# A change to a kernel

A Trainium2 kernel in raw Bass. Each change is traced through the code before it is run; then its result is given, and at the end why.

## The inputs

From the reference program:

~~~python
kernel_name = 'mk_xattn_ffn_d4_seqx_r8_3784f4'
~~~

The reference program's inputs, by name, type and shape:

~~~text
x: float32 [8, 256, 128]
ctx_1024: float32 [8, 512, 128]
fside_BxS2_0: float32 [8, 512]
mask_Bx1xSxS2_ik0: int32 [8, 1, 256, 512]
mask_BxS2_bf1: bool [8, 512]
L0_ffn_router_w: float32 [16, 128]
L0_ffn_router_b: float32 [16]
L0_ffn_w1: float32 [512, 128]
L0_ffn_b1: float32 [512]
L0_ffn_w2: float32 [128, 512]
L0_ffn_b2: float32 [128]
L1_xattn_Wv: float32 [128, 128]
L1_xattn_Wk: float32 [128, 128]
L1_xattn_Wq: float32 [128, 128]
L1_xattn_Wo: float32 [128, 128]
L1_xattn_bo: float32 [128]
L1_ffn_norm1_w: float32 [128]
L1_ffn_w1: float32 [512, 128]
L1_ffn_act_scale: float32 [1]
L1_ffn_act_bias: float32 [1]
L1_ffn_norm2_w: float32 [512]
L1_ffn_w2: float32 [128, 512]
L2_xattn_Wq: float32 [1024, 128]
L2_xattn_Wkv: float32 [2048, 128]
L2_xattn_Wout: float32 [128, 1024]
L2_xattn_b_out: float32 [128]
L2_ffn_wqkv: float32 [2, 128, 1536]
L2_ffn_q_scale: float32 [2, 64]
L2_ffn_k_scale: float32 [2, 64]
L2_ffn_wo: float32 [2, 512, 128]
L2_ffn_ln_g: float32 [2, 128]
L2_ffn_ln_b: float32 [2, 128]
L2_ffn_w1: float32 [2, 128, 682]
L2_ffn_b1: float32 [2, 682]
L2_ffn_w2: float32 [2, 341, 128]
L2_ffn_b2: float32 [2, 128]
L3_xattn_wq: float32 [128, 128]
L3_xattn_bq: float32 [128]
L3_xattn_wk: float32 [128, 128]
L3_xattn_bk: float32 [128]
L3_xattn_wv: float32 [128, 128]
L3_xattn_bv: float32 [128]
L3_xattn_wo: float32 [128, 128]
L3_xattn_bo: float32 [128]
L3_ffn_clip_x: float32 [1]
L3_ffn_clip_down: float32 [1]
L3_ffn_w_gate: float32 [352, 128]
L3_ffn_w_up: float32 [352, 128]
L3_ffn_w_down: float32 [128, 352]
~~~

## The kernel

This version passes the check below. Parts that the changes do not touch are left out, as marked.

~~~python
import numpy as np
import concourse.bass as bass
from concourse import mybir
from contextlib import ExitStack
F32 = mybir.dt.float32
BF16 = mybir.dt.bfloat16
I32 = mybir.dt.int32
U8 = mybir.dt.uint8
ACT = mybir.ActivationFunctionType
ALU = mybir.AluOpType
AX = mybir.AxisListType
P = 128
B = 8
D = 128
S = 256
KV = 512
TPB = S // P
CPB = KV // P
# ... lines 19 to 21 left out
HEADS = 16
# ... lines 23 to 26 left out
        self.sem = ctx.enter_context(nc.semaphore(name))
        self.before = 0
    def after(self, n):
        return self.sem, n + self.before
# ... lines 31 to 37 left out
    def index(self, u, m):
        return (self.lead + u * self.per + m) % len(self.banks)
    def bank(self, u, m):
        return self.banks[self.index(u, m)]
# ... lines 42 to 44 left out
    def full(self, i, u, m):
        s, n = self.at(i, u, m)
        return self.filled[s].after(n + 1)
# ... lines 48 to 52 left out
    def drains(self, u, m):
        return self.drained[self.index(u, m)].sem
# ... lines 55 to 79 left out
        self.unit_copied = [sig("even_unit_copied"), sig("odd_unit_copied")]
        self.scores_ready = sig("scores_ready")
        self.max_ready = sig("max_ready")
        self.probs_ready = sig("probs_ready")
        self.turned = sig("turned")
        self.turned_copied = sig("turned_copied")
        self.pv_done = sig("pv_done")
        self.pv_copied = sig("pv_copied")
        self.sums_inverted = sig("sums_inverted")
        self.inv_step = sig("inv_step")
        self.inv_split = sig("inv_split")
# ... lines 91 to 94 left out
        self.passed = sig("passed")
# ... lines 96 to 101 left out
        self.unshifted = sig("unshifted")
        self.rotated = sig("rotated")
# ... lines 104 to 116 left out
        self.zeroed = sig("zeroed")
        self.h_moved = sig("h_moved")
# ... lines 119 to 162 left out
    at = at_bf = 0
# ... lines 164 to 203 left out
        self.halves = [range(w * tiles // 2, (w + 1) * tiles // 2) for w in range(2)]
# ... lines 205 to 238 left out
        sb = lambda name, shape, dt=F32: sbuf(m, ctx, f"{name}_l0x", shape, dt)
        norm = Norm(m, ctx, NT, "l0x", buffers=1)
        ctxT = sb("ctxT", [P, (B + 1) * KV])
        rows = sb("rows", [P, (B + 1) * CPB, D])
        xnT = sb("xnT", [P, (B + 2) * S])
        xs = [sb(f"xs{u}", [P, S]) for u in range(2)]
        nmax, sums, inv = sb("nmax", [P, 2, TPB]), sb("sums", [P, 2, TPB]), sb("inv", [P, 2, TPB])
        probs = [sb(f"probs{j}", [P, KV]) for j in range(TPB)]
        pT = [sb(f"pT{j}", [P, CPB, P]) for j in range(TPB)]
        TURNS = NT // 4
        ring = Ring([psum(m, ctx, f"ring{n}_l0x", [P, 512]) for n in range(2)], m.filled, m.drained, 0, lead=TURNS)
        first = lambda f: (0, 0, f - ring.lead)
        s_ps = [psum(m, ctx, f"s_ps{j}_l0x", [P, KV]) for j in range(TPB)]
        t_ps = [psum(m, ctx, f"t_ps{j}_l0x", [P, KV]) for j in range(TPB)]
# ... lines 253 to 316 left out
                def scores(i, u, j):
                    b = 2 * i + u
                    if j == 0:
                        pe.wait_ge(*m.h_moved.after(b + 1))
                    pe.matmul(s_ps[j][:], xs[u][:, j * P:(j + 1) * P], ctxT[:, bass.ds(b * KV, KV)], start=True, stop=True)\
                        .then_inc(m.scores_ready.sem, 1)
# ... lines 323 to 349 left out
def turn_all(m, pe, act, ring, first, src, dst, at0=0):
    for f in range(NT // 4):
        at = first(at0 + f)
# ... lines 353 to 361 left out
def l0_block_ffn(m):
    nc, d, x, k = m.nc, m.dram, m.x, m.consts
    NB, TOP, HC = 16, 4, 4
    LOW, CHOSEN = -3.0e38, 3.0e38
    T, BT = B * S, 512
    STEPS, TS = T // BT, BT // P
    with ExitStack() as ctx:
        sb = lambda name, shape, dt=F32: sbuf(m, ctx, f"{name}_l0f", shape, dt)
# ... lines 370 to 378 left out
        hT = sb("hT", [P, HC, T])
# ... lines 380 to 382 left out
        CHOICE = STEPS * HC
        SPREAD = CHOICE + 2
        ring = Ring([psum(m, ctx, f"ring{n}_l0f", [P, BT]) for n in range(4)], m.filled, m.drained, HC // 2, lead=TURNS + 1)
# ... lines 386 to 510 left out
def head_attention(m, tag, hd, wq, wk, wv, wo, bo, bq=None, bk=None, bv=None, mask=None, key_mask=None, key_bias=None):
    nc, d, x, k = m.nc, m.dram, m.x, m.consts
    small = hd == D // HEADS
    G = 4 if small else 2
    NG = HEADS // G
# ... lines 516 to 518 left out
    VF = 1 if small else CPB * VW // 512
    UNITS = HEADS * TPB
# ... lines 521 to 525 left out
    DEEP, RING = (4, 2) if small else (2, 4)
    LAST, SUMS, SPREAD = 0, 1, 2
    OUT = SPREAD + NG // 2
    Q = OUT + 1
    K = Q + (0 if small else HEADS * S // 512)
    V = K + (1 if small else 0)
    GROUP = V + VF
    PER = GROUP + NG - 1
    after = {LAST: 2, SUMS: 3, OUT: 13} if small else {LAST: 1, SUMS: 2, OUT: 9}
# ... lines 535 to 538 left out
    order = sorted(range(PER), key=lambda f: (after[f], f < GROUP, f))
    in_halves = lambda f: f == LAST or f >= GROUP
    steps = [[(f, 1) for f in order if in_halves(f) and after[f] == n - 1] + [(f, 0) for f in order if after[f] == n] for n in range(UNITS)]
    due = [[f for f in order if after[f] + in_halves(f) == n] for n in range(UNITS)]
    assert max(after[f] for f in range(Q, V)) < UNITS - DEEP and max(after[f] for f in range(GROUP)) < UNITS - 1
    with ExitStack() as ctx:
        norm = Norm(m, ctx, NT, tag, buffers=1)
        sb = lambda name, shape, dt=F32: sbuf(m, ctx, f"{name}_{tag}", shape, dt)
# ... lines 547 to 554 left out
        nmax = sb("nmax", [P, 2, UNITS])
        sums = sb("sums", [P, 2, TPB, HEADS])
        inv = sb("inv", [P, TPB * HEADS])
        inv_rest, nothing = sb("inv_rest", [P, TPB * HEADS]), sb("nothing", [P, TPB * HEADS])
        inv_parts = sb("inv_parts", [P, TPB, 3, HEADS], BF16)
        invT = sb("invT", [P, S], BF16)
        probs = [sb(f"probs{n}", [P, KV]) for n in range(2 * DEEP)]
        minus_s = [sb(f"minus_s{n}", [P, KV]) for n in range(2 * DEEP)]
        pT = [sb(f"pT{n}", [P, G, CPB, S]) for n in range(2)]
        o = [sb(f"o{u}", [P, NG, S]) for u in range(2)]
        padded, first_zeros, later_zeros, zeros = [], [], [], [o[1][:], xnT[:, B * S:], nothing[:], invT[:]]
        if small:
            PAIR = HEADS // 2
# ... lines 568 to 602 left out
        ring = Ring([psum(m, ctx, f"ring{n}_{tag}", [P, 512]) for n in range(RING)], m.filled, m.drained, PER,
                    lead=TURNS + (TURNS if small else 0) + GROUP - Q)
        T0 = 1 if small else 0
        s_ps = [psum(m, ctx, f"s_ps{n}_{tag}", [P, KV]) for n in range(DEEP)]
        t_ps = [psum(m, ctx, f"t_ps{n}_{tag}", [P, KV]) for n in range(2)]
# ... lines 608 to 611 left out
        turn = lambda i, u, f: (i, u, order.index(f))
        prepared = lambda f: first(0) if small and f == K else (0, 0, f - GROUP)
        last_turn = lambda i, u: (i - 1 + u, 1 - u)
        ahead = lambda i, u, n: (i, u, n) if n < UNITS else (i + u, 1 - u, n - UNITS)
# ... lines 616 to 625 left out
        with nc.Block() as block:
# ... lines 627 to 780 left out
                def drain(i, u, f, at, unused=False):
                    if unused and V <= f:
                        dve.wait_ge(*ring.full(*at))
                        dve.sem_inc(ring.drains(*at[1:]), 1)
                        return
                    if SPREAD <= f < OUT:
                        if f == SPREAD:
                            dve.wait_ge(*(ring.empty(*turn(i, u, LAST)) if i is not PAIRS else ring.empty(PAIRS, 0, LAST)))
                        dve.wait_ge(*ring.full(*at))
                        g = 2 * (f - SPREAD)
                        og = o[1 - u][:, g:g + 2, :].rearrange("p g t -> p (g t)")
                        dve.tensor_tensor(og, ring.bank(*at[1:])[:], og, ALU.mult).then_inc(ring.drains(*at[1:]), 1)
                    if f == OUT:
                        dve.wait_ge(*ring.full(*at))
                        rows = m.x_padded[:, bass.ds(TPB * (2 * i + u), TPB), :]
                        dve.tensor_tensor(rows, ring.bank(*at[1:])[:, 0:TPB * D].rearrange("p (t d) -> p t d", d=D), rows, ALU.add)\
                            .then_inc(ring.drains(*at[1:]), 1)
                    if V <= f < GROUP:
                        dve.wait_ge(*ring.full(*at))
                        if small:
                            to = v[1 - u][:].rearrange("p c (h w) -> p (c h) w", w=W)[:, :, 0:hd]
                            dve.tensor_copy(to, ring.bank(*at[1:])[:].rearrange("p (n e) -> p n e", e=hd)).then_inc(ring.drains(*at[1:]), 1)
                        else:
                            c, half = divmod(f - V, VW // 512)
                            dve.tensor_copy(v[1 - u][:, c, cols512(half)], ring.bank(*at[1:])[:]).then_inc(ring.drains(*at[1:]), 1)
# ... lines 806 to 856 left out
            def _(act):
                def drain(i, u, f, at, unused=False):
                    if unused and f < V:
                        act.wait_ge(*ring.full(*at))
                        act.sem_inc(ring.drains(*at[1:]), 1)
                        return
                    if in_halves(f):
                        act.wait_ge(*ring.full(*at))
                        to = o[1 - u][:, NG - 1, :] if f == LAST else o[u][:, f - GROUP, :]
                        act.activation(to, ring.bank(*at[1:])[:, 0:S], ACT.Copy).then_inc(ring.drains(*at[1:]), 1)
                    if f == SUMS:
                        act.wait_ge(*ring.full(*at))
                        act.activation(invT[0:3 * HEADS, :], ring.bank(*at[1:])[0:3 * HEADS, 0:S], ACT.Copy).then_inc(ring.drains(*at[1:]), 1)
                    if Q <= f < K:
                        act.wait_ge(*ring.full(*at))
                        h = 2 * (f - Q)
                        act.activation(q[1 - u][:, h:h + 2, :].rearrange("p h s -> p (h s)"), ring.bank(*at[1:])[:], ACT.Copy)\
                            .then_inc(ring.drains(*at[1:]), 1)
                    if K <= f < V:
                        act.wait_ge(*ring.full(*at))
                        to = k_all[:]
                        if bk is None:
                            act.activation(to, ring.bank(*at[1:])[:], ACT.Copy).then_inc(ring.drains(*at[1:]), 1)
                        else:
                            act.activation(to, ring.bank(*at[1:])[:], ACT.Identity, bias=bk_s[:, 0:1]).then_inc(ring.drains(*at[1:]), 1)
# ... lines 882 to 893 left out
                if small:
                    act.wait_ge(*m.ready_made.after(1))
                    for f in range(TURNS):
# ... lines 897 to 901 left out
                        else:
                            act.activation(q_all[:, cols512(f)], ring.bank(*at[1:])[:], ACT.Identity, bias=bq_s[:, 0:1],
                                           scale=hd ** -0.5).then_inc(ring.drains(*at[1:]), 1)
                for f in range(V if small else Q, GROUP):
                    drain(-1, 1, f, prepared(f))
                def exponential(i, u, n):
                    h, j = divmod(n, TPB)
                    act.wait_ge(*m.max_ready.after(UNITS * (2 * i + u) + n + 1))
                    act.activation(probs[n % (2 * DEEP)][:], minus_s[n % (2 * DEEP)][:], ACT.Exp, bias=nmax[:, u, n:n + 1], scale=-1.0,
                                   accum_out=sums[:, u, j, h:h + 1]).then_inc(m.probs_ready.sem, 1)
# ... lines 912 to 934 left out
            def _(pe):
# ... lines 936 to 1005 left out
                def scores(i, u, n):
                    h, j = divmod(n, TPB)
                    out = s_ps[n % DEEP][:]
                    if small and n == 0:
                        pe.wait_ge(*m.stacked[u].after(16 * NSTACK * (i + 1)))
                    pe.matmul(out, q[u][:, h, j * P:(j + 1) * P], kT[u][:, h // 2, :] if small else ctxT[u][:], start=True, stop=True)\
                        .then_inc(m.scores_ready.sem, 1)
# ... lines 1013 to 1092 left out
def pair_attention(m, tag, wq, wk, wv, wo, bo, bq=None, bk=None, bv=None, mask=None, mask_t=None, key_bias=None):
    nc, d, x, k = m.nc, m.dram, m.x, m.consts
    HD, PP = D // HEADS, HEADS // 2
    T = B * PP
    LEAD = 7
    NST, NV = 3, 2
# ... lines 1099 to 1105 left out
    XT, Q, K, V, MX, OT, ONT, OUT = range(8)
# ... lines 1107 to 1120 left out
    with ExitStack() as ctx:
        sb = lambda name, shape, dt=F32: sbuf(m, ctx, f"{name}_{tag}", shape, dt)
# ... lines 1123 to 1130 left out
        kT = [sb(f"kT{u}", [P, PP, KV], BF16) for u in range(NST)]
# ... lines 1132 to 1135 left out
        nmax = [sb(f"nmax{u}", [P, TPB, 2, 4]) for u in range(2)]
# ... lines 1137 to 1139 left out
        pT = [sb(f"pT{u}", [P, 2, CPB, S]) for u in range(4)]
# ... lines 1141 to 1154 left out
        s_ps = [psum(m, ctx, f"s_ps{n}_{tag}", [P, KV]) for n in range(2)]
# ... lines 1156 to 1177 left out
        with nc.Block() as block:
# ... lines 1179 to 1275 left out
            def _(pool):
# ... lines 1277 to 1306 left out
                def split_max(b, half):
# ... lines 1308 to 1313 left out
                    nothing = zero[:, 0:TPB * 8].rearrange("p (t w n) -> p t w n", t=TPB, w=2)
# ... lines 1315 to 1330 left out
                order = []
# ... lines 1332 to 1343 left out
            def _(dve):
# ... lines 1345 to 1352 left out
                def scale(b):
# ... lines 1354 to 1373 left out
                def normalise(b, j):
                    heads = misc[:].rearrange("p (h w) -> p h w", w=32)
                    dve.wait_ge(*is_filled(OT, b, j))
                    dve.reciprocal(inv[:, j, :], heads[:, :, HD]).then_inc(m.sums_inverted.sem, 1)
                    dve.wait_ge(*m.sums_inverted.after(TPB * b + j + 1))
                    dve.tensor_tensor(on[:, j, :].rearrange("p (h e) -> p h e", e=HD), heads[:, :, 0:HD],
                                      inv[:, j, :].unsqueeze(2).to_broadcast([P, HEADS, HD]), ALU.mult).then_inc(m.misc_drained.sem, 1)
# ... lines 1381 to 1423 left out
            def _(act):
# ... lines 1425 to 1436 left out
                def drain(job, b, half):
# ... lines 1438 to 1495 left out
            def _(pe):
# ... lines 1497 to 1553 left out
                def scores(t, j):
                    b, p = divmod(t, PP)
                    if p == 0 and j == 0:
                        pe.wait_ge(*landed(m.stack_landed, b, STACKED))
                    for w in range(2):
                        if 2 * t + j >= 1:
                            pe.wait_ge(*m.s_drained[w].after(2 * t + j))
                        rows = slice(64 * w, 64 * w + R1)
                        pe.matmul(s_ps[w][:], q[b % NST][rows, p, j * P:(j + 1) * P], kT[b % NST][rows, p, :], start=True, stop=True)\
                            .then_inc(m.s_filled[w].sem, 1)
# ... lines 1564 to 1629 left out
def l1_bit_ffn(m):
    nc, d, x, k = m.nc, m.dram, m.x, m.consts
    H = 512
    HC = H // P
    STEPS = 4
    TS = NT // STEPS
    EPS_NORM, EPS_Q, QMAX = 1e-8, 1e-5, 127.0
    with ExitStack() as ctx:
        sb = lambda name, shape, dt=F32: sbuf(m, ctx, f"{name}_l1f", shape, dt)
# ... lines 1639 to 1653 left out
        t_ps = [psum(m, ctx, f"t_ps{j}_l1f", [P, 512]) for j in range(2)]
# ... lines 1655 to 1665 left out
        with nc.Block() as block:
# ... lines 1667 to 1750 left out
            def _(act):
# ... lines 1752 to 1759 left out
                def square_hidden(i):
                    act.wait_ge(*m.scales_ready.after(1))
                    for j in range(TS):
                        act.wait_ge(*m.scores_ready.after(TS * i + j + 1))
                        act.sem_inc(m.passed.sem, 1)
                        act.activation(h[:, bass.ds(TS * i + j, 1), :].rearrange("p t n -> p (t n)"), h_ps[j][:], ACT.Relu,
                                       scale=cc[0][:, bass.ds(TS * i + j, 1)]).then_inc(m.act_step.sem, 1)
# ... lines 1767 to 1775 left out
                    for j in range(TS):
                        act.activation(junk[:, j, :], h[:, bass.ds(TS * i + j, 1), :].rearrange("p t n -> p (t n)"), ACT.Square,
                                       accum_out=ss[1][:, bass.ds(TS * i + j, 1)]).then_inc(m.squares_summed.sem, 1)
# ... lines 1779 to 1835 left out
        at = first(w)
        bank = ring.bank(*at[1:])[:].rearrange("p (t e) -> p t e", e=half)
# ... lines 1838 to 1845 left out
def local_attention(m, layer):
    nc, d, x, k = m.nc, m.dram, m.x, m.consts
    NH, HD = 8, 64
    INNER = NH * HD
    NG = NH // 2
    BAND = 3 * P
    TILES = (slice(0, P), slice(P, BAND))
    DEEP, RING = 2, 4
    QK = 0
    TURN = QK + 2 * TPB
    V = TURN + 2 * TPB
    LAST = V + TPB
    SUMS = LAST + 1
    SPREAD = SUMS + 1
# ... lines 1860 to 1871 stand in the diff
    with ExitStack() as ctx:
        sb = lambda name, shape, dt=F32: sbuf(m, ctx, f"{name}_l2a{layer}", shape, dt)
        wqkv = sb("wqkv", [P, 3 * INNER])
        wo = sb("wo", [P, NG, D])
        scales = sb("scales", [P, 2, HD])
        ta, tb = sb("ta", [P, 2, TPB, HD]), sb("tb", [P, 2, TPB, HD])
        hb = sb("hb", [P, NT, D])
        hT = sb("hT", [P, (B + 3) * S])
        hs = [sb(f"hs{u}", [P, S]) for u in range(2)]
        qk = sb("qk", [P, TPB, 2, NH, HD])
        sq = sb("sq", [P, TPB, 2 * INNER])
# ... lines 1883 to 1889 stand in the diff
        sums = sb("sums", [P, 2, TPB, NH])
        inv, inv_rest, nothing = [sb(n, [P, TPB * NH]) for n in ("inv", "inv_rest", "nothing")]
        inv_parts = sb("inv_parts", [P, TPB, 3, HEADS], BF16)
        invT = sb("invT", [P, S], BF16)
        minus_s = [sb(f"minus_s{n}", [P, BAND]) for n in range(2 * DEEP)]
        probs = [sb(f"probs{n}", [P, BAND]) for n in range(2 * DEEP)]
        pT = [sb(f"pT{n}", [P, 2, 3, P]) for n in range(2)]
        o = [sb(f"o{u}", [P, NG, S]) for u in range(2)]
        ring = Ring([psum(m, ctx, f"ring{n}_l2a{layer}", [P, 512]) for n in range(RING)], m.filled, m.drained, PER,
                    lead=SHIFTS + TURNS + len(AHEAD_OF_LOOP))
        s_ps = [psum(m, ctx, f"s_ps{n}_l2a{layer}", [P, 512]) for n in range(DEEP)]
        t_ps = [psum(m, ctx, f"t_ps{n}_l2a{layer}", [P, 512]) for n in range(2)]
        first = lambda f: (0, 0, f - ring.lead)
# ... lines 1903 to 1909 stand in the diff
            for hf in range(2):
                to, of = slice(32 * hf, 32 * hf + 32), slice(32 - 32 * hf, 64 - 32 * hf)
                eng.tensor_tensor(other[:, j, w, :, to], qk[:, j, w, :, of], tb[:, w, j, to].unsqueeze(1).to_broadcast([P, NH, 32]),
                                  ALU.mult).then_inc(m.rotated.sem, 1)
        with nc.Block() as block:
            @block.sync
            def _(sp):
                for dst, src in ((wqkv[:], d["L2_ffn_wqkv"][layer]),
                                 (wo[:], d["L2_ffn_wo"][layer].rearrange("(g p) n -> p g n", p=P)),
                                 (scales[:, 0, :], d["L2_ffn_q_scale"][layer].partition_broadcast(P)),
                                 (scales[:, 1, :], d["L2_ffn_k_scale"][layer].partition_broadcast(P))):
                    sp.dma_start(dst, src).then_inc(m.loaded.sem, 16)
# ... lines 1922 to 1934 stand in the diff
                    heads = lambda t: t[:].rearrange("p (t h) -> p t h", h=NH)
                    pool.wait_ge(*m.sums_inverted.after(b + 1))
                    pool.tensor_tensor(part(0), heads(inv), heads(nothing), ALU.add).then_inc(m.inv_step.sem, 1)
# ... lines 1938 to 1940 left out
                    pool.tensor_tensor(part(1), heads(inv_rest), heads(nothing), ALU.add).then_inc(m.inv_step.sem, 1)
                    pool.wait_ge(*m.inv_step.after(3 * b + 3))
                    pool.tensor_tensor(part(2), heads(inv_rest), part(1), ALU.subtract).then_inc(m.inv_split.sem, 1)
                def rotate(b, at):
                    for j in range(TPB):
                        if not (isinstance(b, int) and b == 0):
                            pool.wait_ge(*m.step.after(CHAIN * (b - 1) + 2 * TPB + j + 1))
                            pool.sem_inc(m.passed.sem, 1)
# ... lines 1949 to 1955 stand in the diff
                for b in range(2):
                    rotate(b, lambda f: prepared(b, f))
                def attend(i, u, left=2):
                    split_inv(2 * i + u)
                    if left >= 2:
                        rotate(2 * i + u + 2, lambda f: turn(i, u, f))
# ... lines 1962 to 1964 left out
                attend(PAIRS - 1, 0, left=1)
                attend(PAIRS - 1, 1, left=0)
                split_inv(B)
            @block.vector
            def _(dve):
                shift_tokens(m, None, dve, None, ring, first, hb)
                dve.wait_ge(*m.loaded.after(64))
                for w, (a, bb) in enumerate((("rot_qa", "rot_qb"), ("rot_ka", "rot_kb"))):
                    sc = lambda lo, n: scales[:, w, lo:lo + n].unsqueeze(1).to_broadcast([P, TPB, n])
                    fa = k[a].rearrange("p (t e) -> p t e", e=HD)
                    fb = k[bb].rearrange("p (t e) -> p t e", e=HD)
                    dve.tensor_tensor(ta[:, w], fa, sc(0, HD), ALU.mult).then_inc(m.ready_made.sem, 1)
                    dve.tensor_tensor(tb[:, w, :, 0:32], fb[:, :, 0:32], sc(32, 32), ALU.mult).then_inc(m.ready_made.sem, 1)
                    dve.tensor_tensor(tb[:, w, :, 32:64], fb[:, :, 32:64], sc(0, 32), ALU.mult).then_inc(m.ready_made.sem, 1)
# ... lines 1979 to 1985 stand in the diff
                    dve.tensor_reduce(ss[:, j, :], sq[:, j].rearrange("p (h e) -> p h e", e=HD), AX.X, ALU.add)\
                        .then_inc(m.step.sem, 1)
                    dve.wait_ge(*m.step.after(CHAIN * b + 2 * j + 1))
                    dve.tensor_scalar(ssc[:, j * 2 * NH:(j + 1) * 2 * NH], ss[:, j, :], 1e-24, None, ALU.max).then_inc(m.squares_ready.sem, 1)
                def own_part(b, j, at):
                    if not (isinstance(b, int) and b < 2):
                        dve.wait_ge(*ring.full(*at(TURN + 2 * j + 1)))
                    elif b > 0:
                        dve.wait_ge(*ring.full(*prepared(b - 1, TURN + 2 * j + 1)))
                    dve.wait_ge(*ring.empty(*at(QK + 2 * j + 1)))
                    dve.tensor_tensor(own[:, j], qk[:, j], ta[:, :, j, :].unsqueeze(2).to_broadcast([P, 2, NH, HD]), ALU.mult)\
                        .then_inc(m.step.sem, 1)
                def normalise(b, j):
                    if j == 0:
                        dve.wait_ge(*m.step.after(CHAIN * b + 2 * TPB))
                    if isinstance(b, int) and b == 0:
                        dve.wait_ge(*m.rotated.after(2 * TPB + 2 * (j + 1)))
                    else:
                        dve.wait_ge(*m.rotated.after(4 * TPB * b + 4 * (j + 1)))
                    flat = lambda t: t[:, j].rearrange("p w h e -> p (w h e)")
                    dve.tensor_tensor(flat(own), flat(own), flat(other), ALU.add).then_inc(m.step.sem, 1)
                    dve.wait_ge(*m.step.after(CHAIN * b + 2 * TPB + j + 1))
                    dve.wait_ge(*m.powers_ready.after(TPB * b + j + 1))
                    heads = own[:, j].rearrange("p w h e -> p (w h) e")
                    dve.tensor_tensor(heads, heads, rn[:, j * 2 * NH:(j + 1) * 2 * NH].unsqueeze(2).to_broadcast([P, 2 * NH, HD]),
                                      ALU.mult).then_inc(m.normed.sem, 1)
                def drain(i, u, f, at):
                    if SPREAD <= f < OUT:
                        if f == SPREAD:
                            dve.wait_ge(*(ring.empty(*turn(i, u, LAST)) if i is not PAIRS else ring.empty(PAIRS, 0, 0)))
                        dve.wait_ge(*ring.full(*at))
                        g = 2 * (f - SPREAD)
                        og = o[1 - u][:, g:g + 2, :].rearrange("p g t -> p (g t)")
                        dve.tensor_tensor(og, ring.bank(*at[1:])[:], og, ALU.mult).then_inc(ring.drains(*at[1:]), 1)
                    if f == OUT:
                        dve.wait_ge(*ring.full(*at))
                        rows = m.y_padded[:, bass.ds(TPB * (2 * i + u), TPB), :]
                        dve.tensor_tensor(rows, ring.bank(*at[1:])[:, 0:TPB * D].rearrange("p (t d) -> p t d", d=D), rows, ALU.add)\
                            .then_inc(ring.drains(*at[1:]), 1)
                def invert_sums(b, u):
                    dve.wait_ge(*m.probs_ready.after(TPB * NH * b))
                    dve.wait_ge(*m.inv_split.after(b))
                    dve.reciprocal(inv[:], sums[:, 1 - u].rearrange("p t h -> p (t h)")).then_inc(m.sums_inverted.sem, 1)
                for b in range(2):
                    at = lambda f: prepared(b, f)
                    for j in range(TPB):
                        sum_squares(b, j)
                        own_part(b, j, at)
                    if b == 0:
# ... lines 2035 to 2071 stand in the diff
                attend(PAIRS - 1, 0, left=1)
                attend(PAIRS - 1, 1, left=0)
                invert_sums(B, 0)
                for n, f in enumerate(range(LAST, GROUP)):
                    drain(PAIRS, 0, f, (PAIRS, 0, n))
            @block.scalar
            def _(act):
                shift_tokens(m, None, None, act, ring, first, hb)
                def square(b, j, at):
                    for w in range(2):
                        act.wait_ge(*ring.empty(*at(QK + 2 * j + w)))
                    act.activation(sq[:, j], qk[:, j].rearrange("p w h e -> p (w h e)"), ACT.Square).then_inc(m.h_squared.sem, 1)
                def drain(i, u, f, at, unused=False):
                    if unused:
                        act.wait_ge(*ring.full(*at))
                        act.sem_inc(ring.drains(*at[1:]), 1)
                        return
                    if QK <= f < TURN:
                        j, w = divmod(f - QK, 2)
                        act.wait_ge(*ring.full(*at))
                        act.activation(qk[:, j, w].rearrange("p h e -> p (h e)"), ring.bank(*at[1:])[:], ACT.Copy)\
                            .then_inc(ring.drains(*at[1:]), 1)
# ... lines 2094 to 2102 stand in the diff
                        act.activation(kT[1 - u][:, :, j * P:(j + 1) * P], ring.bank(*at[1:])[:].rearrange("p (g t) -> p g t", t=P), ACT.Copy)\
                            .then_inc(ring.drains(*at[1:]), 1)
                    if V <= f < LAST:
                        act.wait_ge(*ring.full(*at))
                        act.activation(v[1 - u][:, f - V, :], ring.bank(*at[1:])[:], ACT.Copy).then_inc(ring.drains(*at[1:]), 1)
                    if f == SUMS:
                        act.wait_ge(*ring.full(*at))
                        act.activation(invT[0:3 * HEADS, :], ring.bank(*at[1:])[0:3 * HEADS, 0:S], ACT.Copy).then_inc(ring.drains(*at[1:]), 1)
                    if f == LAST or f >= GROUP:
                        act.wait_ge(*ring.full(*at))
                        to = o[1 - u][:, NG - 1, :] if f == LAST else o[u][:, f - GROUP, :]
                        act.activation(to, ring.bank(*at[1:])[:, 0:S], ACT.Copy).then_inc(ring.drains(*at[1:]), 1)
                for f in range(TURNS):
# ... lines 2116 to 2122 stand in the diff
                    act.activation(hs[b % 2][:], hT[:, b * S:(b + 1) * S], ACT.Copy).then_inc(m.h_moved.sem, 1)
                for b, f in AHEAD_OF_LOOP:
# ... lines 2125 to 2147 stand in the diff
                    act.sem_inc(m.passed.sem, 1)
                    act.activation(hs[1 - u][:], hT[:, bass.ds((b + 3) * S, S)], ACT.Copy).then_inc(m.h_moved.sem, 1)
                with act.Fori(0, PAIRS - 1) as i:
                    for u in range(2):
                        attend(i, u)
                attend(PAIRS - 1, 0, left=1)
                attend(PAIRS - 1, 1, left=0)
                for n, f in enumerate(range(LAST, GROUP)):
                    drain(PAIRS, 0, f, (PAIRS, 0, n))
            @block.tensor
            def _(pe):
                shift_tokens(m, pe, None, None, ring, first, hb)
                pe.wait_ge(*m.unshifted.after(1))
                for f in range(SHIFTS):
                    pe.wait_ge(*ring.empty(*first(f)))
                for f in range(TURNS):
                    at = first(SHIFTS + f)
                    pe.wait_ge(*ring.free(*at))
                    for j in range(4):
                        ins = pe.transpose(ring.bank(*at[1:])[:, j * P:(j + 1) * P], hb[:, 4 * f + j, :], k["ident"])
                    ins.then_inc(ring.fills(*at[1:]), 1)
# ... lines 2169 to 2175 stand in the diff
                    if unused:
                        pe.wait_ge(*ring.free(*at))
                        pe.sem_inc(ring.fills(*at[1:]), 1)
                        return
                    if f < TURN:
                        j, w = divmod(f - QK, 2)
                        if prepares is None and f == QK:
                            pe.wait_ge(*m.h_moved.after(b + 2))
                        pe.wait_ge(*ring.free(*at))
                        tokens = hs[u][:, j * P:(j + 1) * P] if prepares is None else hT[:, (TPB * prepares + j) * P:(TPB * prepares + j + 1) * P]
# ... lines 2186 to 2204 left out
                    elif SPREAD <= f < OUT:
                        if f == SPREAD:
                            pe.wait_ge(*(ring.empty(*turn(i, u, SUMS)) if i is not PAIRS else ring.empty(PAIRS, 0, SUMS - LAST)))
                        pe.wait_ge(*ring.free(*at))
                        for t in range(2):
                            g = 2 * (f - SPREAD) + t
                            ins = pe.matmul(bank[:, t * S:(t + 1) * S], k["spread2_bf"][:, g * P:(g + 1) * P], invT[:], start=True, stop=True)
                    elif f == OUT:
                        pe.wait_ge(*ring.free(*at))
                        pe.wait_ge(*(ring.empty(*turn(i, u, OUT - 1)) if i is not PAIRS else ring.empty(PAIRS, 0, OUT - 1 - LAST)))
                        for j in range(TPB):
                            for g in range(NG):
                                ins = pe.matmul(bank[:, j * D:(j + 1) * D], o[1 - u][:, g, j * P:(j + 1) * P], wo[:, g, :], start=(g == 0),
# ... lines 2218 to 2224 stand in the diff
                                rows = slice(HD * hh, HD * (hh + 1))
                                vc = v[of][:, c, (2 * g + hh) * HD:(2 * g + hh + 1) * HD]
                                if c == 0:
                                    ins = pe.matmul(bank[rows, 0:S], vc, pT[g % 2][:, hh, 0:2, :].rearrange("p c t -> p (c t)"),
                                                    start=True, stop=False)
# ... lines 2230 to 2262 stand in the diff
                with pe.Fori(0, PAIRS - 1) as i:
                    for u in range(2):
                        attend(i, u)
                attend(PAIRS - 1, 0, left=1)
                attend(PAIRS - 1, 1, left=0)
                for n, f in enumerate(range(LAST, GROUP)):
# ... lines 2269 to 2278 stand in the diff
    HID = int(D * 4 * 2 / 3)
    ROWS = [min(P, HID - c * P) for c in range(-(-HID // P))]
    NC = len(ROWS)
    T, BT = B * S, 512
    NB, TB = T // BT, BT // P
    with ExitStack() as ctx:
        sb = lambda name, shape, dt=F32: sbuf(m, ctx, f"{name}_l2f{layer}", shape, dt)
# ... lines 2286 to 2293 left out
        hT = sb("hT", [P, T])
# ... lines 2295 to 2298 left out
        ring = Ring([psum(m, ctx, f"ring{n}_l2f{layer}", [P, BT]) for n in range(2 * NC)], m.filled, m.drained, NC,
                    lead=SHIFTS + TURNS)
# ... lines 2301 to 2304 left out
        with nc.Block() as block:
# ... lines 2306 to 2346 left out
            def _(act):
                shift_tokens(m, None, None, act, ring, first, hb)
                act.wait_ge(*m.loaded.after(16 * NLOAD))
                for f in range(TURNS):
                    at = first(SHIFTS + f)
                    act.wait_ge(*ring.full(*at))
                    act.activation(hT[:, f * BT:(f + 1) * BT], ring.bank(*at[1:])[:], ACT.Identity, bias=lb[:, 0:1],
                                   scale=lg[:, 0:1]).then_inc(ring.drains(*at[1:]), 1)
# ... lines 2355 to 2429 left out
def l3_quantised_ffn(m):
    nc, d, x, k = m.nc, m.dram, m.x, m.consts
    I = 352
    ROWS = [min(P, I - c * P) for c in range(-(-I // P))]
    NC, LAST = len(ROWS), ROWS[-1]
    QMAX = 127.0
    T = B * S
    BT = 512
    NB, TB = T // BT, BT // P
    with ExitStack() as ctx:
        sb = lambda name, shape, dt=F32: sbuf(m, ctx, f"{name}_l3f", shape, dt)
# ... lines 2441 to 2449 left out
        top, peak, scale = sb("top", [P, 2]), sb("peak", [1, 2]), sb("scale", [P, 2])
# ... lines 2451 to 2453 left out
        hT, hq = sb("hT", [P, NC, T]), sb("hq", [P, NC, T], BF16)
# ... lines 2455 to 2459 left out
        with nc.Block() as block:
# ... lines 2461 to 2504 left out
                dve.tensor_scalar(diag[:], k["ident"], dscale[:], None, ALU.mult).then_inc(m.ready_made.sem, 1)
# ... lines 2506 to 2581 left out
            def _(pe):
# ... lines 2583 to 2595 left out
                    pe.transpose(max_banks[n][0:1, 0:P], top[:, n:n + 1], k["ident"]).then_inc(m.max_turned.sem, 1)
# ... lines 2597 to 2607 left out
                with pe.Fori(0, NB) as n:
                    for c, r in enumerate(ROWS):
                        if c == 0:
                            pe.wait_ge(*m.hidden_ready.after(NC * n))
                        cols = bass.ds(n * BT, BT)
# ... lines 2613 to 2652 left out
def shape_constants():
# ... lines 2654 to 2677 left out
    scale = (base[None, :] ** power[:, None]).astype(f)
    scale = np.concatenate([scale, scale], -1)
# ... lines 2680 to 2685 left out
    band = []
# ... lines 2687 to 2730 left out
~~~

## The check

Each version is built for the chip and then run in the instruction-level simulator with its race detector on. The run must end, and the outputs must be finite and agree with the reference within bounds. A version can fail by a data race, a semaphore race, a deadlock, NaN or inf, wrong values, a read of memory that it has not written, or a refusal by the build. The simulator fills memory that was never written with NaN and refuses most reads of bytes that still belong to an earlier tile.

## Change 1, to the kernel above

~~~diff
--- before.py
+++ after.py
@@ -1860,12 +1860,12 @@
     OUT = SPREAD + NG // 2
     GROUP = OUT + 1
     PER = GROUP + NG - 1
-    after = {QK: 1, QK + 1: 1, QK + 2: 2, QK + 3: 2, LAST: 1, SUMS: 2, TURN: 1, TURN + 1: 3, TURN + 2: 3, TURN + 3: 4, SPREAD: 5,
-             SPREAD + 1: 5, V: 4, V + 1: 6, OUT: 6}
-    after.update({GROUP + g: 2 * g + 3 for g in range(NG - 1)})
-    SQUARED, SUMMED, OWN = (1, 4), (2, 6), (4, 6)
-    order = sorted(range(PER), key=lambda f: (after[f], f < GROUP, f))
-    due = [[f for f in order if after[f] == n] for n in range(NH)]
+    STEPS = NH // 2
+    when = {QK: 0, QK + 1: 0, QK + 2: 0, QK + 3: 1, LAST: 0, SUMS: 0, TURN: 1, TURN + 1: 1, TURN + 2: 1, TURN + 3: 1, SPREAD: 1,
+            SPREAD + 1: 1, V: 2, V + 1: 2, OUT: 3}
+    when.update({GROUP + g: g + 1 for g in range(NG - 1)})
+    order = sorted(range(PER), key=lambda f: (when[f], f < GROUP, f))
+    due = [[f for f in order if when[f] == s] for s in range(STEPS)]
     SHIFTS, TURNS = 2, NT // 4
     AHEAD_OF_LOOP = [(0, f) for f in range(LAST)] + [(1, f) for f in range(QK, TURN)]
     CHAIN = 3 * TPB
@@ -1883,7 +1883,7 @@
         ss = sb("ss", [P, TPB, 2 * NH])
         ssc, rn = sb("ssc", [P, TPB * 2 * NH]), sb("rn", [P, TPB * 2 * NH])
         own, other = sb("own", [P, TPB, 2, NH, HD]), sb("other", [P, TPB, 2, NH, HD])
-        q = [sb(f"q{u}", [P, NH, S]) for u in range(2)]
+        q = [sb(f"q{u}", [P, NG, S]) for u in range(2)]
         kT = [sb(f"kT{u}", [P, NG, S]) for u in range(2)]
         v = [sb(f"v{u}", [P, TPB, INNER]) for u in range(2)]
         nmax = sb("nmax", [P, 2, NH * TPB])
@@ -1903,7 +1903,7 @@
         prepared = lambda b, f: first(SHIFTS + TURNS + AHEAD_OF_LOOP.index((b, f)))
         turn = lambda i, u, f: (i, u, order.index(f))
         last_turn = lambda i, u: (i - 1 + u, 1 - u)
-        ahead = lambda i, u, n: (i, u, n) if n < NH else (i + u, 1 - u, n - NH)
+        ahead = lambda i, u, g: (i, u, g) if g < STEPS else (i + u, 1 - u, g - STEPS)
         def group_before(i, u, g):
             return turn(i, u, GROUP + g - 2) if g >= 2 else turn(i, u, LAST) if g == 1 else turn(*last_turn(i, u), GROUP + NG + g - 2)
         def other_half(eng, j, w):
@@ -1922,13 +1922,13 @@
                 sp.wait_ge(*m.loaded.after(64))
             @block.gpsimd
             def _(pool):
-                zeros = [hT[:, B * S:], o[1][:], nothing[:], inv_parts[:], invT[:]] + [t[:] for t in q]
+                zeros = [hT[:, B * S:], o[1][:], nothing[:], inv_parts[:], invT[:]]
                 for t in zeros:
                     pool.memset(t, 0.0).then_inc(m.zeroed.sem, 1)
                 pool.memset(sums[:, 1], 1.0).then_inc(m.zeroed.sem, 1)
                 pool.wait_ge(*m.ready_made.after(6))
                 pool.sem_inc(m.passed.sem, 1)
-                pool.wait_ge(*m.zeroed.after(8))
+                pool.wait_ge(*m.zeroed.after(6))
                 pool.sem_inc(m.passed.sem, 1)
                 def split_inv(b):
                     part = lambda r: inv_parts[:, :, r, 0:NH]
@@ -1949,7 +1949,6 @@
                         for w in range(1 if isinstance(b, int) and b == 0 else 2):
                             pool.wait_ge(*ring.empty(*at(QK + 2 * j + w)))
                             other_half(pool, j, w)
-                    for j in range(TPB):
                         cols = slice(j * 2 * NH, (j + 1) * 2 * NH)
                         pool.wait_ge(*m.squares_ready.after(TPB * b + j + 1))
                         pool.tensor_tensor(rn[:, cols], ssc[:, cols], k["minus_half"][:, 0:2 * NH], ALU.pow).then_inc(m.powers_ready.sem, 1)
@@ -1979,7 +1978,7 @@
                 dve.wait_ge(*m.ready_made.after(6))
                 dve.memset(v[1][:], 0.0).then_inc(m.ready_made.sem, 1)
                 dve.memset(pT[(NG - 1) % 2][:], 0.0).then_inc(m.ready_made.sem, 1)
-                dve.wait_ge(*m.zeroed.after(8))
+                dve.wait_ge(*m.zeroed.after(6))
                 dve.sem_inc(m.passed.sem, 1)
                 def sum_squares(b, j):
                     dve.wait_ge(*m.h_squared.after(TPB * b + j + 1))
@@ -2035,37 +2034,42 @@
                         for j in range(TPB):
                             other_half(dve, j, 1)
                             normalise(b, j)
-                def maxima(i, u, n):
-                    dve.wait_ge(*m.scores_ready.after(NH * (2 * i + u) + n + 1))
-                    dve.sem_inc(m.passed.sem, 1)
-                    for j, cols in enumerate(TILES):
-                        dve.tensor_tensor_reduce(out=minus_s[n % (2 * DEEP)][:, cols], in0=s_ps[n % DEEP][:, cols], in1=k["band"][:, cols],
-                                                 scale=-1.0, scalar=3e38, op0=ALU.add, op1=ALU.min,
-                                                 accum_out=nmax[:, u, TPB * n + j:TPB * n + j + 1]).then_inc(m.max_ready.sem, 1)
-                for n in range(DEEP):
-                    maxima(0, 0, n)
+                def maxima(i, u, g):
+                    for n in (2 * g, 2 * g + 1):
+                        dve.wait_ge(*m.scores_ready.after(NH * (2 * i + u) + n + 1))
+                        dve.sem_inc(m.passed.sem, 1)
+                        for j, cols in enumerate(TILES):
+                            dve.tensor_tensor_reduce(out=minus_s[n % (2 * DEEP)][:, cols], in0=s_ps[n % DEEP][:, cols], in1=k["band"][:, cols],
+                                                     scale=-1.0, scalar=3e38, op0=ALU.add, op1=ALU.min,
+                                                     accum_out=nmax[:, u, TPB * n + j:TPB * n + j + 1]).then_inc(m.max_ready.sem, 1)
+                maxima(0, 0, 0)
+                normalise(1, 0)
                 def attend(i, u, left=2):
                     b = 2 * i + u
                     at = lambda f: turn(i, u, f)
-                    for n in range(DEEP, NH + DEEP):
-                        c = n - DEEP
-                        if n < NH or left >= 1:
-                            maxima(*ahead(i, u, n))
-                        if c % 2 == 0:
-                            dve.wait_ge(*ring.full(*group_before(i, u, c // 2)))
-                        dve.wait_ge(*m.turned.after(NH * b + c + 1))
-                        dve.tensor_copy(pT[c // 2 % 2][:, c % 2].rearrange("p c t -> p (c t)"), t_ps[c % 2][:, 0:BAND])\
-                            .then_inc(m.turned_copied.sem, 1)
-                        if c in SUMMED and left >= 2:
-                            sum_squares(b + 2, SUMMED.index(c))
-                        for f in due[c]:
-                            drain(i, u, f, turn(i, u, f))
-                        if c == 0:
+                    for s in range(STEPS):
+                        if s == 0:
                             invert_sums(b, u)
-                        if c < TPB and left >= 1:
-                            normalise(b + 1, c)
-                        if c in OWN and left >= 2:
-                            own_part(b + 2, OWN.index(c), at)
+                        if s + 1 < STEPS or left >= 1:
+                            maxima(*ahead(i, u, s + 1))
+                        dve.wait_ge(*ring.full(*group_before(i, u, s)))
+                        dve.wait_ge(*m.turned.after(NH * b + 2 * s + 1))
+                        dve.tensor_copy(pT[s % 2][:, 0].rearrange("p c t -> p (c t)"), t_ps[0][:, 0:BAND]).then_inc(m.unit_copied[0].sem, 1)
+                        if s == 0 and left >= 1:
+                            normalise(b + 1, 1)
+                        if s == 1 and left >= 2:
+                            sum_squares(b + 2, 0)
+                            own_part(b + 2, 0, at)
+                        if s == 2:
+                            for f in range(SPREAD, OUT):
+                                drain(i, u, f, turn(i, u, f))
+                            if left >= 2:
+                                sum_squares(b + 2, 1)
+                        if s == 3:
+                            if left >= 2:
+                                own_part(b + 2, 1, at)
+                                normalise(b + 2, 0)
+                            drain(i, u, OUT, turn(i, u, OUT))
                 with dve.Fori(0, PAIRS - 1) as i:
                     for u in range(2):
                         attend(i, u)
@@ -2094,9 +2098,8 @@
                     if TURN <= f < V and (f - TURN) % 2 == 0:
                         cols = slice((f - TURN) // 2 * P, ((f - TURN) // 2 + 1) * P)
                         act.wait_ge(*ring.full(*at))
-                        bank = ring.bank(*at[1:])[:].rearrange("p (g t) -> p g t", t=P)
-                        act.activation(q[1 - u][0:HD, 0:NH:2, cols], bank[0:HD], ACT.Copy)
-                        act.activation(q[1 - u][HD:P, 1:NH:2, cols], bank[HD:P], ACT.Copy).then_inc(ring.drains(*at[1:]), 1)
+                        act.activation(q[1 - u][:, :, cols], ring.bank(*at[1:])[:].rearrange("p (g t) -> p g t", t=P), ACT.Copy)\
+                            .then_inc(ring.drains(*at[1:]), 1)
                     if TURN <= f < V and (f - TURN) % 2:
                         j = (f - TURN) // 2
                         act.wait_ge(*ring.full(*at))
@@ -2116,7 +2119,7 @@
                     at = first(SHIFTS + f)
                     act.wait_ge(*ring.full(*at))
                     act.activation(hT[:, f * 512:(f + 1) * 512], ring.bank(*at[1:])[:], ACT.Copy).then_inc(ring.drains(*at[1:]), 1)
-                act.wait_ge(*m.zeroed.after(8))
+                act.wait_ge(*m.zeroed.after(6))
                 for f in range(TURNS):
                     act.wait_ge(*ring.empty(*first(SHIFTS + f)))
                 for b in (1, 2):
@@ -2125,23 +2128,26 @@
                     drain(-1, 1, f, prepared(b, f))
                     if f in (QK + 1, QK + 3):
                         square(b, (f - QK) // 2, lambda f: prepared(b, f))
-                def exponentials(i, u, n):
-                    for j, cols in enumerate(TILES):
-                        act.wait_ge(*m.max_ready.after(TPB * (NH * (2 * i + u) + n) + j + 1))
-                        act.activation(probs[n % (2 * DEEP)][:, cols], minus_s[n % (2 * DEEP)][:, cols], ACT.Exp,
-                                       bias=nmax[:, u, TPB * n + j:TPB * n + j + 1], scale=-1.0,
-                                       accum_out=sums[:, u, j, n:n + 1]).then_inc(m.probs_ready.sem, 1)
-                for n in range(DEEP):
-                    exponentials(0, 0, n)
+                def exponentials(i, u, g):
+                    for n in (2 * g, 2 * g + 1):
+                        for j, cols in enumerate(TILES):
+                            act.wait_ge(*m.max_ready.after(TPB * (NH * (2 * i + u) + n) + j + 1))
+                            act.activation(probs[n % (2 * DEEP)][:, cols], minus_s[n % (2 * DEEP)][:, cols], ACT.Exp,
+                                           bias=nmax[:, u, TPB * n + j:TPB * n + j + 1], scale=-1.0,
+                                           accum_out=sums[:, u, j, n:n + 1]).then_inc(m.probs_ready.sem, 1)
+                exponentials(0, 0, 0)
                 def attend(i, u, left=2):
                     b = 2 * i + u
-                    for n in range(DEEP, NH + DEEP):
-                        if n < NH or left >= 1:
-                            exponentials(*ahead(i, u, n))
-                        for f in due[n - DEEP]:
+                    for s in range(STEPS):
+                        act.wait_ge(*ring.full(*group_before(i, u, s)))
+                        act.wait_ge(*m.turned.after(NH * b + 2 * s + 2))
+                        act.activation(pT[s % 2][:, 1].rearrange("p c t -> p (c t)"), t_ps[1][:, 0:BAND], ACT.Copy).then_inc(m.unit_copied[1].sem, 1)
+                        if s + 1 < STEPS or left >= 1:
+                            exponentials(*ahead(i, u, s + 1))
+                        for f in due[s]:
                             drain(i, u, f, turn(i, u, f), unused=f < (LAST, TURN, 0)[left])
-                        if n - DEEP in SQUARED and left >= 2:
-                            square(b + 2, SQUARED.index(n - DEEP), lambda f: turn(i, u, f))
+                            if f in (QK + 1, QK + 3) and left >= 2:
+                                square(b + 2, (f - QK) // 2, lambda f: turn(i, u, f))
                     if left == 0:
                         return
                     act.wait_ge(*ring.full(*turn(i, u, V + TPB - 1)))
@@ -2169,7 +2175,7 @@
                 pe.wait_ge(*m.loaded.after(64))
                 for f in range(TURNS):
                     pe.wait_ge(*ring.empty(*first(SHIFTS + f)))
-                pe.wait_ge(*m.zeroed.after(8))
+                pe.wait_ge(*m.zeroed.after(6))
                 def fill(i, u, f, at, prepares=None, unused=False):
                     b = 2 * i + u
                     bank = ring.bank(*at[1:])
@@ -2218,7 +2224,8 @@
                                                 stop=(g == NG - 1))
                     else:
                         of, g = (1 - u, NG - 1) if f == LAST else (u, f - GROUP)
-                        pe.wait_ge(*m.turned_copied.after(NH * b + (0 if f == LAST else 2 * (g + 1))))
+                        for copied in m.unit_copied:
+                            pe.wait_ge(*copied.after(STEPS * b + (0 if f == LAST else g + 1)))
                         pe.wait_ge(*ring.free(*at))
                         for c in range(TPB):
                             for hh in range(2):
@@ -2230,33 +2237,34 @@
                                 else:
                                     ins = pe.matmul(bank[rows, P:S], vc, pT[g % 2][:, hh, 2, :], start=False, stop=True)
                     ins.then_inc(ring.fills(*at[1:]), 1)
-                def scores(i, u, n):
-                    out = s_ps[n % DEEP]
-                    pe.matmul(out[:, 0:P], q[u][:, n, 0:P], kT[u][:, n // 2, 0:P], start=True, stop=True)
-                    pe.matmul(out[:, P:BAND], q[u][:, n, P:S], kT[u][:, n // 2, :], start=True, stop=True)\
-                        .then_inc(m.scores_ready.sem, 1)
+                def scores(i, u, g):
+                    halves = [(s_ps[hh], slice(HD * hh, HD * (hh + 1))) for hh in range(2)]
+                    for out, rows in halves:
+                        pe.matmul(out[:, 0:P], q[u][rows, g, 0:P], kT[u][rows, g, 0:P], start=True, stop=True)
+                    for out, rows in halves:
+                        pe.matmul(out[:, P:BAND], q[u][rows, g, P:S], kT[u][rows, g, :], start=True, stop=True).then_inc(m.scores_ready.sem, 1)
                 for b, f in AHEAD_OF_LOOP:
                     fill(-1, 1, f, prepared(b, f), prepares=b)
                 for f in range(TURN, LAST):
                     pe.wait_ge(*ring.empty(*prepared(0, f)))
-                for n in range(DEEP):
-                    scores(0, 0, n)
+                scores(0, 0, 0)
                 pe.wait_ge(*m.ready_made.after(8))
                 def attend(i, u, left=2):
                     b = 2 * i + u
-                    for n in range(NH):
-                        if n + DEEP == NH and left >= 1:
+                    for s in range(STEPS):
+                        if s + 1 == STEPS and left >= 1:
                             for f in range(TURN, V):
                                 pe.wait_ge(*ring.empty(*turn(i, u, f)))
-                        if n + DEEP < NH or left >= 1:
-                            pe.wait_ge(*m.max_ready.after(TPB * (NH * b + n + 1)))
-                            scores(*ahead(i, u, n + DEEP))
-                        pe.wait_ge(*m.probs_ready.after(TPB * (NH * b + n + 1)))
-                        pe.wait_ge(*m.turned_copied.after(NH * b + n - 1))
-                        for c in range(3):
-                            ins = pe.transpose(t_ps[n % 2][:, c * P:(c + 1) * P], probs[n % (2 * DEEP)][:, c * P:(c + 1) * P], k["ident"])
-                        ins.then_inc(m.turned.sem, 1)
-                        for f in due[n]:
+                        if s + 1 < STEPS or left >= 1:
+                            pe.wait_ge(*m.max_ready.after(TPB * (NH * b + 2 * s + 2)))
+                            scores(*ahead(i, u, s + 1))
+                        pe.wait_ge(*m.probs_ready.after(TPB * (NH * b + 2 * s + 2)))
+                        for n in (2 * s, 2 * s + 1):
+                            pe.wait_ge(*m.unit_copied[n % 2].after(STEPS * b + s))
+                            for c in range(3):
+                                ins = pe.transpose(t_ps[n % 2][:, c * P:(c + 1) * P], probs[n % (2 * DEEP)][:, c * P:(c + 1) * P], k["ident"])
+                            ins.then_inc(m.turned.sem, 1)
+                        for f in due[s]:
                             fill(i, u, f, turn(i, u, f), unused=f < (LAST, TURN, 0)[left])
                     for f in range(V, LAST):
                         pe.wait_ge(*ring.empty(*turn(i, u, f)))
@@ -2269,10 +2277,10 @@
                     fill(PAIRS, 0, f, (PAIRS, 0, n))
         ring.close(GROUP - LAST)
         for s, n in ((m.loaded, 64), (m.ready_made, 8), (m.step, CHAIN * B), (m.inv_step, 3 * (B + 1)),
-                     (m.inv_split, B + 1), (m.unshifted, 1), (m.zeroed, 8), (m.h_moved, B + 1),
+                     (m.inv_split, B + 1), (m.unshifted, 1), (m.zeroed, 6), (m.h_moved, B + 1),
                      (m.h_squared, TPB * B), (m.rotated, 4 * TPB * B), (m.squares_ready, TPB * B), (m.powers_ready, TPB * B),
                      (m.normed, TPB * B), (m.scores_ready, NH * B), (m.max_ready, TPB * NH * B),
-                     (m.probs_ready, TPB * NH * B), (m.turned, NH * B), (m.turned_copied, NH * B), (m.sums_inverted, B + 1)):
+                     (m.probs_ready, TPB * NH * B), (m.turned, NH * B), (m.unit_copied[0], STEPS * B), (m.unit_copied[1], STEPS * B), (m.sums_inverted, B + 1)):
             s.before += n
 def gelu_ffn(m, layer):
     nc, d, x, k = m.nc, m.dram, m.x, m.consts
~~~

### Trace

1. The diff in order.
 - The schedule `after` becomes `when`, over STEPS=4; `order` and `due` follow.
 - `q` shrinks to [P, NG, S]; `ahead` counts groups.
 - Pool zero list drops two memsets; every `zeroed` count goes 8 to 6.
 - Pool `rotate` merges its two `j` loops.
 - DVE `maxima` works by pair; `invert_sums`, `normalise`, `sum_squares`, `own_part` and the drains move; the t_ps[0] copy signals `unit_copied[0]`.
 - ACT drains `q` in one copy, copies t_ps[1] (`unit_copied[1]`), does `exponentials` by pair, and calls `square` after QK+1 and QK+3.
 - PE scores use 64-row operands; waits move to `unit_copied`; the closing list is changed.

2. Counts. `zeros` holds 5 entries plus `sums`, so 6 increments meet `after(6)`. `unit_copied[0]` and `[1]` each rise 4 per batch, 32 in all, and the list adds STEPS * B = 32. `scores_ready` rises 2 per call and 4 calls per batch give NH=8. `sums[:, 1]` is still written before the first reciprocal.

3. Numbers. QK 0..3, TURN 4..7, V 8,9, LAST 10, SUMS 11, SPREAD 12,13, OUT 14, GROUP 15..17, PER 18. Slots in `order`: 0 QK, 1 QK+1, 2 QK+2, 3 LAST, 4 SUMS | 5 GROUP, 6 QK+3, 7..10 TURN..+3, 11,12 SPREAD | 13 GROUP+1, 14,15 V | 16 GROUP+2, 17 OUT. Two batches take 36 slots, a multiple of 4 banks.

4. Are the row-split scores legal and right? Rows 0:64 go to s_ps[0] and rows 64:128 to s_ps[1], which are different banks, so the Trainium skill's PSUM page warning about two row tiles writing one bank does not bite. The second write to each bank has start=True; it clears bits, not data, and its columns are disjoint. The ACT copy fills all of `q`, so no zero half is needed. Legal and equal in value.

5. Are s_ps, minus_s and probs reused safely? `scores(s+1)` waits `max_ready` 2*(8b+2s+2), so both maxima of group s are done. At s=2, minus_s[2,3] are rewritten for group 3; their readers, the exponentials of group 1, were awaited by PE through `probs_ready` at s=1 before scores(3). The probs transposes of group 1 also precede scores(3) in PE order, and matmuls complete in order. Closed.

6. t_ps and pT. The transpose of group s waits `unit_copied[n % 2]` at 4b+s. GROUP+g waits both at 4b+g+1, LAST at 4b. Before each copy both engines wait `ring.full(group_before)`: s=0 the previous GROUP+2, s=1 LAST, s=2 GROUP, s=3 GROUP+1. Each names the last reader of pT[s % 2]. ACT reads t_ps[1] and DVE reads t_ps[0], separate banks.

7. `step` order on DVE for batch b+2: squares 0, own 0, squares 1, own 1, normalise 0 (s=3), normalise 1 (next batch, s=0). That gives 6(b+2)+1..6, the values the waits expect. The prologue does `normalise(1, 0)` and attend(0) does `normalise(1, 1)`; attend(6), left=1, does `normalise(7, 1)`. Complete.

8. Deadlock? DVE at s=1 needs TURN+1 full (slot 8), which needs slot 4, SUMS, drained by ACT at s=0. SUMS needs the split after `invert_sums`, which is DVE's first act at s=0. Slot 9 needs GROUP drained by ACT at s=1, after exponentials(2), whose maxima DVE issues before its own waits. SPREAD (slots 11, 12) is drained at DVE s=2, freeing slots 15 and 16. DVE `normalise(b + 2, 0)` at s=3 needs the pool's j=0 power, which now follows only j=0 work. No cycle appears.

9. `invert_sums(b)` reads sums[:, 1-u]; ACT rewrites it at its s=3 after a `max_ready` that DVE signals later than the reciprocal. Closed.

10. `rn`, `ssc`, `other`. The pool's write of rn for j follows `squares_ready` of that batch, which DVE signals after `normalise` of the batch before. `other[:, j]` is guarded by `step.after(CHAIN * (b - 1) + 2 * TPB + j + 1)`. Closed.

11. `qk` has one buffer. ACT's QK drains in attend(b) write batch b+2 over batch b+1. Readers of b+1 are ACT's square, DVE's `own_part` and the pool's `other_half`. The drain itself waits only `ring.full`. What orders it after the pool?
 - Before the change, QK and QK+1 drained at c=1 after exponentials(3), whose maxima followed `normalise(b+1, 0)`, which waits `rotated` for j=0. QK+2 and QK+3 drained at c=2, behind exponentials(4) and so behind `normalise(b+1, 1)`.
 - Now j=0: `normalise(b+1, 0)` stands at s=3 of attend(b-1), before maxima(b, 1). ACT's exponentials(1) at s=0 wait for that. QK and QK+1 are covered.
 - QK+3 at s=1 follows exponentials(2), whose maxima come after `normalise(b+1, 1)`. Covered.
 - QK+2 is `when` 0. It is j=1, w=0, so ACT writes qk[:, 1, 0] at s=0 after exponentials(1) only. DVE issues maxima(b, 1) before `normalise(b + 1, 1)`.

12. Does another path close it? Take attend(0): the pool's rotate(1) at j=1 reads qk[:, 1, 0] and lifts `rotated` from 12 to 14. `normalise(1, 0)` waits rotated 12 and powers_ready 3, both reached in rotate(1) j=0. `normalise(1, 1)` waits 16, but comes too late. `invert_sums(0, 0)` waits inv_split 0. In a middle trip b=3, `invert_sums` waits inv_split 3, given by split_inv(2), which the pool does before rotate(4). PE's QK+2 fill waits `h_moved` (through QK) and a free bank, slot 16 of the previous batch, drained by ACT; neither descends from the pool's j=1 read. PE's SUMS wait on the split comes in slot 4, after slot 2. `own_part(1, 1)` covers DVE's read only. Nothing printed orders the pool's read against ACT's overwrite. The matmul lines after the QK wait are left out, but ACT's drain is printed.

13. Weighing. Counts, banks, rows and liveness hold. The one fault found is a write-after-read on qk[:, 1, 0] between ACT and the pool, present from the first attend. In time the pool usually reads far earlier, so values may be right, but a detector that asks for an order should report it. The forecast is a data race.

Verdict before the run: it fails with a data race (chance of passing: 22 in 100).

### Result

The version failed with a data race.

~~~text
RaceCondition: Single-core race (core 0)
WRITE(qk_l2a0) without proper synchronization with prior op READ(qk_l2a0) which is Pool instruction #233, but this WRITE is only synchronized with Pool instructions through #232.
Prior Instruction I-10817 :  PL TensorTensor wait:S[bank2_drained]>=84 out=[dt.float32@other_l2a0_set+1024:[[2048, 128], [64, 8], [1, 32]]] in=[dt.float32@qk_l2a0_set+1056:[[2048, 128], [64, 8], [1, 32]], dt.float32@tb_l2a0_set+64:[[256, 128], [0, 8], [1, 32]]] op=AluOpType.mult  update:S[rotated]++1
Current Instruction I-11630 : ACT Activation wait:S[bank2_filled]>=R[Activation_tmp_11627] out=[dt.float32@qk_l2a0_set+1024:[[2048, 128], [1, 512]]] in=[dt.float32@ring2_l2a0_set:[[512, 128], [1, 512]], 0, 1, 0] func=ActivationFunctionType.Copy  update:S[bank2_drained]++1
~~~

## Trying a fix

Steps 11 and 12 found it: Pool #233 reads `qk` at offset +1056, inside the 512 elements from +1024 (qk[:, 1, 0]) that ACT I-11630 overwrites, draining QK + 2. Giving QK + 2 `when` 1 puts that drain after exponentials(2), behind `normalise(b + 1, 1)` and its wait on `rotated`.

~~~diff
--- before.py
+++ after.py
@@ -1862,5 +1862,5 @@
     PER = GROUP + NG - 1
     STEPS = NH // 2
-    when = {QK: 0, QK + 1: 0, QK + 2: 0, QK + 3: 1, LAST: 0, SUMS: 0, TURN: 1, TURN + 1: 1, TURN + 2: 1, TURN + 3: 1, SPREAD: 1,
+    when = {QK: 0, QK + 1: 0, QK + 2: 1, QK + 3: 1, LAST: 0, SUMS: 0, TURN: 1, TURN + 1: 1, TURN + 2: 1, TURN + 3: 1, SPREAD: 1,
             SPREAD + 1: 1, V: 2, V + 1: 2, OUT: 3}
     when.update({GROUP + g: g + 1 for g in range(NG - 1)})
~~~

ACT now reaches QK + 2 only after maxima of group 2, which follow the DVE wait for all of the pool's j=1 reads. LAST, SUMS, GROUP and QK + 2 move to slots 2 to 5; slots from 6 on and all totals stay. TURN + 1 now needs GROUP drained, which follows exponentials(2) and maxima already issued by DVE, so no cycle forms. The remaining risk is a second hidden race or an order resting on lines left out. Chance of passing: 85 in 100.

The patched version passed the check.

The pass confirms that `QK + 2: 1` cures the race and that the moved slots 2 to 5 neither deadlock nor bring a new report; it does not test a chip, where the patched version was not run. No extra wait is added. What is given up is the drain of QK + 2 at s=0, one entry of the new schedule.

## Why change 1 failed

Two engines that touch the same bytes, one of them writing, need a chain of waits between them; being early in time is not an order. The Trainium skill's architecture page calls unsynchronised access by independent engines a real hazard. In the passing kernel `exponentials` of n=4 stood before this drain and carried that chain. A chip could give `other` the next batch's values if Pool lagged; not run.

The trace in hindsight. The forecast was right and the cause is the real one. Step 11 decided it: "QK+2 is `when` 0" puts the write ahead of `normalise(b + 1, 1)`. Step 12 looked for other paths and found none; it touched left-out matmul lines, but ACT's printed drain carries the argument, and the message settles the doubt. The patched version's pass agrees with steps 2, 4 to 7, 9 and 10; the slots of step 3 and the slot argument of step 8 hold for the failing version, since the patch renumbers slots 2 to 5. The trace named no second fault, and none showed.

To carry over. When a drain into a single-buffered tensor moves to an earlier step, check for each slice that every reader on another engine is still ordered before it, including orders once inherited through a third engine's wait.
